# A change to a kernel

A Trainium2 kernel in Tile for eight cores. Each change is traced through the code before it is run; then its result is given, and at the end why.

## The inputs

From the reference program:

~~~python
kernel_name = 'mk_seq_preln_d1_jaxref_r4_e9ffb5'
~~~

The reference program's inputs, by name, type and shape, before any split over the cores:

~~~text
L0_attn_x: bfloat16 [2, 2048, 256]
L0_attn_Wq: bfloat16 [256, 256]
L0_attn_bq: bfloat16 [256]
L0_attn_Wk: bfloat16 [256, 256]
L0_attn_bk: bfloat16 [256]
L0_attn_Wv: bfloat16 [256, 256]
L0_attn_bv: bfloat16 [256]
L0_attn_Wo: bfloat16 [256, 256]
L0_attn_bo: bfloat16 [256]
L0_attn_decay_params: bfloat16 [16, 2]
L0_attn_mix_weights: bfloat16 [16, 2]
L0_ffn_W1: bfloat16 [1024, 256]
L0_ffn_b1: bfloat16 [1024]
L0_ffn_W2: bfloat16 [256, 1024]
L0_ffn_b2: bfloat16 [256]
~~~

## The kernel

This version passes the check below. Parts that the changes do not touch are left out, as marked.

~~~python
from concourse import mybir, bass
F = mybir.dt.float32
B = mybir.dt.bfloat16
A = mybir.AluOpType
AF = mybir.ActivationFunctionType
AX = mybir.AxisListType
ET = mybir.EngineType
PSUM = bass.MemoryType.PSUM
SHIFT = 50.0
EPS = 1e-5
SAFE_COUNT = 1024
def input_shard_spec():
    g = ("core_b", "hbm")
    return {
        "L0_attn_Wq": (g, None), "L0_attn_Wk": (g, None), "L0_attn_Wv": (g, None),
        "L0_attn_bq": (g,), "L0_attn_bk": (g,),
        "L0_attn_decay_params": (g, None), "L0_attn_mix_weights": (g, None),
    }
def kernel(tc, ins, outs):
    nc = tc.nc
    out = outs[0]
    x = ins["L0_attn_x"]
    G = [list(range(8))]
    pools = []
    def pool(**kw):
        p = tc.tile_pool(**kw)
        pools.append(p)
        return p.__enter__()
    cst = pool(name="cst", bufs=1)
    wrk = pool(name="wrk", bufs=2)
    ppool = pool(name="pp", bufs=6)
    spool = pool(name="sps", bufs=2, space=PSUM)
    opool = pool(name="ops", bufs=1, space=PSUM)
    mpool = pool(name="mps", bufs=1, space=PSUM)
    def misc(shape, dt=F, name="m"):
        return mpool.tile(shape, dt, name=name, tag="misc")
# ... lines 37 to 39 left out
        def matmul(*a, **k):
            nmm[0] += 1
            return nc.tensor.matmul(*a, **k)
        @staticmethod
        def transpose(*a, **k):
            nmm[0] += 1
            return nc.tensor.transpose(*a, **k)
    pid = nc.sync.partition_id()
    bat = (pid >> 2).with_bounds(min_val=0, max_val=1)
    xb = [cst.tile([128, 4, 256], B, name=f"xb{i}") for i in range(4)]
    xv = x.rearrange("b (n t p) c -> (b n) p t c", n=4, t=4, p=128)
    def load_x(i):
        nc.sync.dma_start(out=xb[i][:], in_=xv[bass.ds(bat * 4 + i, 1)].rearrange("o p t c -> (o p) t c"))
    def vec(name):
        return ins["L0_" + name].rearrange("(o c) -> o c", o=1)
    small = cst.tile([128, 144], B, name="small")
    brow = small[:, 0:128].rearrange("p (a c) -> p a c", a=2)
    pf = small[:, 128:144].rearrange("p (k h n) -> p k h n", k=2, h=4)
    wqkv = cst.tile([64, 3, 256], B, name="wqkv")
    load_x(0)
    for k, nm in enumerate(("decay_params", "mix_weights")):
        nc.scalar.dma_start(out=pf[:, k].rearrange("p h n -> p (h n)"),
                            in_=ins["L0_attn_" + nm].rearrange("(o h) n -> o (h n)", o=1).broadcast_to([128, 8]))
    nc.scalar.dma_start(out=wqkv[:, 1, :], in_=ins["L0_attn_Wk"][:, :])
    nc.scalar.dma_start(out=wqkv[:, 0, :], in_=ins["L0_attn_Wq"][:, :])
    nc.scalar.preload_act_table_set("natural_log_exp_and_others")
    nc.gpsimd.dma_start(out=brow[:, 1, :], in_=vec("attn_bk").broadcast_to([128, 64]))
    nc.gpsimd.dma_start(out=brow[:, 0, :], in_=vec("attn_bq").broadcast_to([128, 64]))
    nc.gpsimd.dma_start(out=wqkv[:, 2, :], in_=ins["L0_attn_Wv"][:, :])
    for i in range(1, 4):
        load_x(i)
    wo_ld = cst.tile([128, 2, 256], B, name="wo_ld")
    nc.sync.dma_start(out=wo_ld[:], in_=ins["L0_attn_Wo"].rearrange("(a p) c -> p a c", p=128))
    w1_ld = cst.tile([128, 8, 256], B, name="w1_ld")
    nc.sync.dma_start(out=w1_ld[:], in_=ins["L0_ffn_W1"].rearrange("(a p) c -> p a c", p=128))
    w2_ld = cst.tile([128, 2, 1024], B, name="w2_ld")
    nc.sync.dma_start(out=w2_ld[:], in_=ins["L0_ffn_W2"].rearrange("(a p) c -> p a c", p=128))
    borow = cst.tile([1, 256], B, name="borow")
    bvrow = cst.tile([1, 16, 16], B, name="bvrow")
    b1row = cst.tile([8, 128], B, name="b1row")
    b2row = cst.tile([1, 256], B, name="b2row")
    nc.sync.dma_start(out=borow[:], in_=vec("attn_bo"))
    nc.sync.dma_start(out=bvrow[:].rearrange("p a b -> p (a b)"), in_=vec("attn_bv"))
    nc.sync.dma_start(out=b1row[:], in_=ins["L0_ffn_b1"].rearrange("(k p) -> k p", p=128))
    nc.sync.dma_start(out=b2row[:], in_=vec("ffn_b2"))
    xres = cst.tile([128, 4, 256], B, name="xres")
# ... lines 86 to 90 left out
    ident = cst.tile([128, 128], B, name="ident")
    onesb = cst.tile([128, 512], B, name="onesb")
    epst = cst.tile([128, 1], F, name="epst")
    tio = cst.tile([128, 512], F, name="tio")
    tir = cst.tile([128, 512], F, name="tir")
    dio = cst.tile([128, 128], F, name="dio")
    dab = cst.tile([128, 128], F, name="dab")
    vaug = cst.tile([128, 16, 4, 32], B, name="vaug")
    nc.vector.memset(onesb[:], 1.0)
    nc.vector.memset(epst[:], EPS)
    nhalf = cst.tile([128, 4], F, name="nhalf")
    nc.gpsimd.memset(nhalf[:], -0.5)
    nc.gpsimd.affine_select(out=ident[:], in_=onesb[:, 0:128], pattern=[[-1, 128]], compare_op=A.is_equal,
                            fill=0.0, base=0, channel_multiplier=1)
    nc.gpsimd.iota(dio[:], pattern=[[1, 128]], base=0, channel_multiplier=-1, allow_small_or_imprecise_dtypes=True)
    nc.gpsimd.iota(tio[:], pattern=[[1, 512]], base=0, channel_multiplier=0, allow_small_or_imprecise_dtypes=True)
    nc.gpsimd.iota(tir[:], pattern=[[-1, 512]], base=512, channel_multiplier=0, allow_small_or_imprecise_dtypes=True)
    nc.vector.memset(vaug[:, :, :, 16:32], 1.0)
    qraw = [cst.tile([128, 512], B, name=f"qraw{i}") for i in range(4)]
    qup = [cst.tile([128, 512], B, name=f"qup{i}") for i in range(4)]
    qdn = [cst.tile([128, 512], B, name=f"qdn{i}") for i in range(4)]
    qdg = [cst.tile([128, 4, 512], B, name=f"qdg{i}") for i in range(4)]
    kraw = [cst.tile([128, 512], B, name=f"kraw{i}") for i in range(4)]
    k1a = [cst.tile([128, 512], B, name=f"k1a{i}") for i in range(4)]
    k1b = [cst.tile([128, 512], B, name=f"k1b{i}") for i in range(4)]
    xnT = [cst.tile([128, 2, 512], B, name=f"xnT{i}") for i in range(4)]
    ka = {}
    kb = {}
    wT = cst.tile([128, 2, 2, 4, 2, 16], B, name="wT")
    wvT = cst.tile([128, 2, 64], B, name="wvT")
    UP = cst.tile([128, 512], B, name="UP")
    DN = cst.tile([128, 512], B, name="DN")
    UPm = cst.tile([128, 512], B, name="UPm")
    C = cst.tile([128, 2], F, name="C")
    mask = cst.tile([128, 4, 128], F, name="mask")
    woT = cst.tile([128, 4, 256], B, name="woT")
    w1T = cst.tile([128, 2, 1024], B, name="w1T")
    w2T = cst.tile([128, 8, 256], B, name="w2T")
    xrb = cst.tile([128, 4, 256], F, name="xrb")
    b2b = cst.tile([128, 256], F, name="b2b")
    b1c = cst.tile([128, 8], F, name="b1c")
    bsel8 = cst.tile([8, 8, 128], B, name="bsel8")
    lnst = [cst.tile([128, 4, 6], F, name=f"lnst{i}") for i in range(4)]
    lnmv = cst.tile([128, 4, 4, 2], F, name="lnmv")
    lnrs = cst.tile([128, 4, 4], F, name="lnrs")
    xn = [cst.tile([128, 4, 256], B, name=f"xn{i}") for i in range(4)]
    def bn(i, ts):
        for t in ts:
            nc.vector.bn_stats(lnst[i][:, t, :], xb[i][:, t, :])
    def aggr(i, ts):
        for t in ts:
            nc.vector.bn_aggr(lnmv[:, i, t, :], lnst[i][:, t, :])
    def stats(i):
        bn(i, range(4))
        aggr(i, range(4))
    def rstd(i, lo=0, hi=4):
        nc.scalar.activation(lnrs[:, i, lo:hi], lnmv[:, i, lo:hi, 1], AF.Ln, bias=epst[:])
        nc.scalar.activation(lnrs[:, i, lo:hi], lnrs[:, i, lo:hi], AF.Exp, scale=-0.5)
    panchor = [None]
    def rstd_pool(i):
        nc.gpsimd.tensor_scalar(lnrs[:, i, :], lnmv[:, i, :, 1], EPS, None, A.add)
        panchor[0] = nc.gpsimd.tensor_tensor(lnrs[:, i, :], lnrs[:, i, :], nhalf[:], A.pow)
    def norm(i, ts=range(4), eng=None):
        for t in ts:
            (eng or nc.vector).tensor_scalar(xn[i][:, t, :], xb[i][:, t, :], lnmv[:, i, t, 0:1],
                                             lnrs[:, i, t:t + 1], A.subtract, A.mult)
    pcol = cst.tile([128, 8], F, name="pcol")
    mix4, qbc, kbc = pcol[:, 4:5], pcol[:, 2:3], pcol[:, 3:4]
    tails = {}
    def prep_start():
        V = nc.vector
        pr = cst.tile([128, 2, 4, 2], F, name="pr")
        dpc = cst.tile([128, 4, 2], F, name="dpc")
        mxx = cst.tile([128, 4, 1], F, name="mxx")
        mex = cst.tile([128, 4, 2], F, name="mex")
        eex = cst.tile([128, 4, 2], F, name="eex")
        msum = cst.tile([128, 4, 1], F, name="msum")
        sel8 = cst.tile([128, 8], F, name="sel8")
        sel64 = cst.tile([128, 4, 16], F, name="sel64")
        psel = cst.tile([128, 2, 8], F, name="psel")
        bsel = cst.tile([128, 2, 64], F, name="bsel")
        V.tensor_scalar(dpc[:], pf[:, 0], 0.01, 0.9999, A.max, A.min)
        nc.scalar.activation(pr[:, 0], dpc[:], AF.Ln)
        V.tensor_tensor(mxx[:], pf[:, 1, :, 0:1], pf[:, 1, :, 1:2], A.max)
        V.tensor_tensor(mex[:], pf[:, 1], mxx[:].broadcast_to([128, 4, 2]), A.subtract)
        nc.scalar.activation(eex[:], mex[:], AF.Exp)
        V.tensor_reduce(sel8[:], ident[:].rearrange("p (k d) -> p k d", d=16), AX.X, A.add)
# ... lines 178 to 188 left out
        mk8 = cst.tile([128, 4, 2, 128], F, name="mk8")
# ... lines 190 to 194 left out
        wm = opool.tile([128, 512], F, name="wm", tag="ops")
        wps = spool.tile([128, 3, 512], F, name="wps", tag="S")
# ... lines 197 to 199 left out
        for i in (1, 0, 2):
            for e in range(2):
                o = (i * 2 + e) * 64
                PE.transpose(wpb[:, o:o + 64], wqkv[:, i, e * 128:e * 128 + 128], ident[0:64, 0:64])
        for _ in range(5):
            warm(wm)
# ... lines 206 to 221 left out
        ps = spool.tile([128, 3, 512], F, name="ps0", tag="S")
        tp, kp = ps[:, 0, :].bitcast(B), ps[:, 2, :]
        tq = wps[:, 2, :].bitcast(B)
        qp = misc([128, 512], name="qp")[:]
        for t in range(4):
            for e, d in ((0, tp), (1, tq)):
                PE.transpose(d[:, t * 128:t * 128 + 128], xn[0][:, t, e * 128:e * 128 + 128], ident[:])
        for _ in range(2):
            warm(wm)
        V.tensor_tensor(bsel[:], brow[:], sel64[:].rearrange("p h d -> p (h d)").unsqueeze(1).broadcast_to(
            [128, 2, 64]), A.mult)
        V.tensor_copy(xnT[0][:, 0, :], tp[:, 0:512])
        nc.scalar.activation(xnT[0][:, 1, :], tq[:, 0:512], AF.Copy)
        V.tensor_reduce(pcol[:, 2:4], bsel[:], AX.X, A.add)
        for kind, pp in ((0, qp), (1, kp)):
            for e in range(2):
                PE.matmul(pp, lhsT=wT[:, kind, e].rearrange("p h n d -> p (h n d)"),
                          rhs=xnT[0][:, e, :], start=(e == 0), stop=(e == 1))
        nc.scalar.activation(mk8[:, 0:3], mk8[:, 0:3], AF.Exp)
        nc.gpsimd.tensor_tensor(mask[:, 0:3], mk8[:, 0:3, 0, :], mk8[:, 0:3, 1, :], A.add)
        nc.scalar.activation(qraw[0][:], qp, AF.Identity, bias=qbc)
        for n in range(2):
            nc.scalar.activation(mk8[:, 3, n], dab[:], AF.Exp, scale=pr[:, 0, 3, n:n + 1],
                                 bias=pr[:, 1, 3, n:n + 1])
        nc.gpsimd.tensor_tensor(mask[:, 3:4], mk8[:, 3:4, 0, :], mk8[:, 3:4, 1, :], A.add)
        nc.gpsimd.tensor_tensor(UPm[:], UP[:], mix4.broadcast_to([128, 512]), A.mult)
        for _ in range(4):
            warm(wm)
        bn(1, (0, 1, 2))
        V.tensor_scalar(kraw[0][:, 0:256], kp[:, 0:256], kbc, mix4, A.add, A.mult)
        diag_q(0, V, (0,))
        diag_k(0, V, (0,), (0, 2))
        diag_k(0, V, (1,), (1, 2))
        diag_q(0, V, (1,))
        def after(gi):
            if gi == 0:
                V.tensor_scalar(kraw[0][:, 256:512], kp[:, 256:512], kbc, mix4, A.add, A.mult)
                diag_k(0, V, (0,), (2, 3))
                diag_k(0, V, (1,), (2, 4))
            if gi == 1:
                diag_q(0, V, (2,))
                bn(1, (3,))
                aggr(1, range(4))
                rstd_pool(1)
            if gi == 2:
                diag_q(0, V, (3,))
                vproj(0)
            if gi == 3:
                norm(1)
            if gi < 4:
                for _ in range(3):
                    warm(wm)
            if gi == 4:
                V.tensor_tensor(qdn[0][:], qraw[0][:], DN[:], A.mult)
                step()
                step()
                drain(gi)
                bn(2, (0, 1))
                step()
                step()
                drain(gi)
            if gi == 5:
                bn(2, (2, 3))
                step()
                aggr(2, range(4))
                rstd_pool(2)
            if gi == 6:
                norm(2)
            if gi == 7:
                step()
                bn(3, range(4))
            if gi == 8:
                aggr(3, range(4))
                rstd_pool(3)
                for t in oT:
                    nc.gpsimd.memset(t[:], 0.0)
                nc.gpsimd.memset(okf[:], 1.0)
            if gi == 9:
                norm(3)
        return after
    def warm(ps, n=512):
        PE.matmul(ps[:, 0:n], lhsT=onesb[:, 0:128], rhs=onesb[:, 0:n], start=True, stop=True)
    def diag_k(i, eng, which=(0, 1), cs=(0, 4)):
        c0, c1 = cs
        kv4 = kraw[i][:].rearrange("p (a c) -> p a c", a=4)[:, c0:c1]
        if 0 in which:
            eng.tensor_tensor(k1a[i][:].rearrange("p (a c) -> p a c", a=4)[:, c0:c1], kv4,
                              DN[:, 384:512].unsqueeze(1).broadcast_to([128, c1 - c0, 128]), A.mult)
        if 1 in which:
            eng.tensor_tensor(k1b[i][:].rearrange("p (a c) -> p a c", a=4)[:, c0:c1], kv4,
                              UP[:, 0:128].unsqueeze(1).broadcast_to([128, c1 - c0, 128]), A.mult)
    def diag_q(i, eng, cs=range(4)):
        for c in cs:
            if c < 3:
                eng.tensor_tensor(qdg[i][:, c, 128 * (c + 1):512], qraw[i][:, 128 * (c + 1):512],
                                  UP[:, 0:128 * (3 - c)], A.mult)
            if c > 0:
                eng.tensor_tensor(qdg[i][:, c, 0:128 * c], qraw[i][:, 0:128 * c],
                                  DN[:, 512 - 128 * c:512], A.mult)
    def kver(i, a, m):
        d = ka if a else kb
        if (i, 0) not in d:
            t = cst.tile([128, 512], B, name=f"k{'a' if a else 'b'}{i}_0")
            nc.vector.tensor_tensor(t[:], kraw[i][:], DN[:] if a else UP[:], A.mult)
            d[i, 0] = t
        if (i, m) not in d:
            t = cst.tile([128, 512], B, name=f"k{'a' if a else 'b'}{i}_{m}")
            nc.vector.tensor_scalar(t[:], d[i, 0][:], C[:, m - 1:m], None, A.mult)
            d[i, m] = t
    def vproj(i):
        vp = misc([128, 4, 64], name="vp")
        for t in range(4):
            for e in range(2):
                PE.matmul(vp[:, t, :], lhsT=xnT[i][:, e, t * 128:t * 128 + 128], rhs=wvT[:, e, :],
                                 start=(e == 0), stop=(e == 1))
        return nc.vector.tensor_copy(vaug[:, 4 * i:4 * i + 4, :, 0:16], vp[:].rearrange("p t (h d) -> p t h d", h=4))
    def prep_k(i):
        tp = misc([128, 512], name="tp")[:].bitcast(B)
        for e in range(2):
            for t in range(4):
                o = e * 512 + t * 128
                PE.transpose(tp[:, o:o + 128], xn[i][:, t, e * 128:e * 128 + 128], ident[:])
            if e == 0:
                yield
        nc.vector.tensor_copy(xnT[i][:, 0, :], tp[:, 0:512])
        nc.vector.tensor_copy(xnT[i][:, 1, :], tp[:, 512:1024])
        yield
        pp = misc([128, 512], name="pp")[:]
        for e in range(2):
            PE.matmul(pp, lhsT=wT[:, 1, e].rearrange("p h n d -> p (h n d)"), rhs=xnT[i][:, e, :],
                             start=(e == 0), stop=(e == 1))
            if e == 0:
                yield
        t = cst.tile([128, 512], B, name=f"kb{i}_0")
        nc.vector.scalar_tensor_tensor(t[:], pp, kbc, UPm[:], A.add, A.mult)
        kb[i, 0] = t
        kver(i, False, i - 1)
        yield
        nc.vector.tensor_scalar(kraw[i][:], pp, kbc, mix4, A.add, A.mult)
        yield
        late[0] = vproj(i)
        yield
    def prep_q(i):
        pp = misc([128, 512], name="pq")[:]
        for e in range(2):
            PE.matmul(pp, lhsT=wT[:, 0, e].rearrange("p h n d -> p (h n d)"), rhs=xnT[i][:, e, :],
                             start=(e == 0), stop=(e == 1))
            if e == 0:
                yield
        nc.vector.tensor_scalar(qraw[i][:], pp, qbc, None, A.add)
        nc.vector.tensor_tensor(qup[i][:], qraw[i][:], UP[:], A.mult)
        if i < 3:
            nc.vector.tensor_tensor(qdn[i][:], qraw[i][:], DN[:], A.mult)
        with tc.issue_after(panchor[0].ins):
            diag_k(i, nc.gpsimd)
            diag_q(i, nc.gpsimd)
        with tc.issue_after(anchor[0].ins):
            for X in range(i):
                kver(X, True, i - X - 1)
            for X in range(i + 1, 4):
                kver(X, False, X - i - 1)
        yield
    quant = {}
    asum = {}
    thrs = {}
    def absum(nm, w_ld):
        w = w_ld[:].rearrange("p a b -> p (a b)")
        asum[nm] = cst.tile([128, 4], F, name="asum" + nm)
        for k in range(4):
            with tc.issue_after(late[0].ins):
                nc.vector.tensor_reduce(asum[nm][:, k:k + 1], w[:, 512 * k:512 * k + 512], AX.X, A.add,
                                        apply_absolute_value=True)
            yield
    def thresholds(nm):
        ahl = cst.tile([128, 2, 4], B, name="ahl" + nm)
        nc.vector.tensor_copy(ahl[:, 0], asum[nm][:])
        nc.vector.tensor_tensor(ahl[:, 1], asum[nm][:], ahl[:, 0], A.subtract)
        yield
        ps = misc([128, 8], name="gps")
        PE.matmul(ps[:], lhsT=onesb[:, 0:128], rhs=ahl[:].rearrange("p a b -> p (a b)"), start=True, stop=True)
        gsum = cst.tile([128, 1], F, name="gsum" + nm)
        nc.vector.tensor_reduce(gsum[:], ps[:], AX.X, A.add)
        thr = cst.tile([128, 2], F, name="thr" + nm)
        nc.vector.tensor_scalar(thr[:, 0:1], gsum[:], 0.5 / 262144.0, 0.5 * EPS, A.mult, A.add)
        nc.vector.tensor_scalar(thr[:, 1:2], thr[:, 0:1], -1.0, None, A.mult)
        thrs[nm] = thr
        yield
    def quantise(nm, w_ld):
        w = w_ld[:].rearrange("p a b -> p (a b)")
        thr = thrs[nm]
        neg = wrk.tile([128, 2048], B, name="neg", bufs=1)
        for k in range(4):
            s = slice(512 * k, 512 * k + 512)
            nc.vector.tensor_scalar(neg[:, s], w[:, s], thr[:, 1:2], None, A.is_lt)
            nc.vector.scalar_tensor_tensor(w[:, s], w[:, s], thr[:, 0:1], neg[:, s], A.is_gt, A.subtract)
            yield
        quant[nm] = w
    def prep_wo():
        wop = cst.tile([128, 2, 16, 32], B, name="wop")
        with tc.issue_after(panchor[0].ins):
            nc.gpsimd.memset(wop[:], 0.0)
        nc.gpsimd.tensor_copy(wop[:, :, :, 0:16], wo_ld[:].rearrange("p a (h d) -> p a h d", h=16))
        with tc.issue_after(panchor[0].ins):
            nc.gpsimd.tensor_copy(bsel8[:], ident[0:8, 0:8].unsqueeze(2).broadcast_to([8, 8, 128]))
        bvp = cst.tile([1, 16, 32], B, name="bvp")
        with tc.issue_after(panchor[0].ins):
            nc.gpsimd.memset(bvp[:], 0.0)
        nc.gpsimd.tensor_copy(bvp[:, :, 0:16], bvrow[:])
        yield
        ps = misc([128, 512], name="wops")[:].bitcast(B)
        for g in range(4):
            for a in range(2):
                o = g * 256 + a * 128
                PE.transpose(ps[:, o:o + 128], wop[:, a, 4 * g:4 * g + 4, :].rearrange("p h d -> p (h d)"),
                                    ident[:])
            if g == 1:
                yield
        nc.vector.tensor_copy(woT[:].rearrange("p a b -> p (a b)"), ps)
        yield
        ps = misc([128, 512], name="bps")[:]
        for g in range(4):
            PE.matmul(ps[:, g:g + 1], lhsT=bvp[:, 4 * g:4 * g + 4, :].rearrange("p h d -> p (h d)"),
                             rhs=onesb[0:1, 0:1], start=True, stop=True)
        PE.matmul(ps[:, 8:16], lhsT=b1row[:], rhs=ident[0:8, 0:8], start=True, stop=True)
        PE.matmul(ps[:, 256:512], lhsT=onesb[0:1, 0:128], rhs=b2row[:], start=True, stop=True)
        bvc = cst.tile([128, 4], B, name="bvc")
        nc.vector.tensor_copy(bvc[:], ps[:, 0:4])
        nc.vector.tensor_copy(b1c[:], ps[:, 8:16])
        nc.vector.tensor_copy(b2b[:], ps[:, 256:512])
        yield
        ps = misc([128, 256], name="bps2")[:]
        PE.matmul(ps, lhsT=onesb[0:1, 0:128], rhs=borow[:], start=True, stop=False)
        for g in range(4):
            PE.matmul(ps, lhsT=bvc[:, g:g + 1].broadcast_to([128, 128]), rhs=woT[:, g, :], start=False,
                             stop=(g == 3))
        bob = cst.tile([128, 256], F, name="bob")
        tails["bob"] = bob
        nc.vector.tensor_copy(bob[:], ps)
        for i in range(4):
            nc.gpsimd.tensor_tensor(xrb[:, i, :], xres[:, i, :], bob[:], A.add)
        yield
    def prep_w1():
        pos = quant["1"]
        for hf in range(2):
            ps = misc([128, 512], name="wtp")[:].bitcast(B)
            for k in range(8):
                PE.transpose(ps[:, k * 128:k * 128 + 128],
                                    pos[:, k * 256 + hf * 128:k * 256 + hf * 128 + 128], ident[:])
                if k == 3:
                    yield
            for k in range(2):
                nc.vector.tensor_copy(w1T[:, hf, 512 * k:512 * k + 512], ps[:, 512 * k:512 * k + 512])
            yield
    def prep_w2():
        pos = quant["2"]
        for hf in range(2):
            ps = misc([128, 512], name="wtp")[:].bitcast(B)
            for k in range(8):
                ft, dh = hf * 4 + k // 2, k % 2
                PE.transpose(ps[:, k * 128:k * 128 + 128],
                                    pos[:, dh * 1024 + ft * 128:dh * 1024 + ft * 128 + 128], ident[:])
                if k == 3:
                    yield
            for k in range(2):
                nc.vector.tensor_copy(w2T[:, hf * 4 + 2 * k:hf * 4 + 2 * k + 2, :].rearrange("p a b -> p (a b)"),
                                      ps[:, 512 * k:512 * k + 512])
            yield
    oT = [cst.tile([128, 16, 32], B, name=f"oT{i}") for i in range(2)]
    snd = [cst.tile([128, 8, 64], B, name=f"snd{i}") for i in range(4)]
    rcv = [cst.tile([128, 8, 64], B, name=f"rcv{i}") for i in range(4)]
    wgat = nc.dram_tensor("wgat", [64, 8, 768], B)
    sgat = nc.dram_tensor("sgat", [128, 8, 144], B)
    oka = cst.tile([128, 2, 4], F, name="oka")
    okg = cst.tile([128, 8, 8], B, name="okg")
    okf = cst.tile([128, 8], B, name="okf")
    fin = [cst.tile([128, 256], B, name=f"fin{i}") for i in range(4)]
    gat = [cst.tile([128, 8, 256], B, name=f"gat{i}") for i in range(4)]
    units = [(I, J, h) for I in range(4) for J in range(16) for h in range(4)]
    groups = [units[k:k + 3] for k in range(0, len(units), 3)]
    opsum = {}
    anchor = [None]
    def scores(gi, filled):
        sp = spool.tile([128, 3, 512], F, name="sp", tag="S")
        diag = {}
        if gi > 5:
            if not filled:
                warm(sp[:, 0, :])
            warm(sp[:, 1, :], 256)
        for u, (I, J, h) in enumerate(groups[gi]):
            X, c = J // 4, J % 4
            hs = slice(32 * h, 32 * h + 32)
            cs = slice(128 * c, 128 * c + 128)
            if X < I:
                PE.matmul(sp[:, u, :], lhsT=ka[X, I - X - 1][hs, cs], rhs=qup[I][hs, :], start=True, stop=True)
            elif X > I:
                PE.matmul(sp[:, u, :], lhsT=kb[X, X - I - 1][hs, cs], rhs=qdn[I][hs, :], start=True, stop=True)
            else:
                PE.matmul(sp[:, u, cs], lhsT=kraw[X][hs, cs], rhs=qraw[I][hs, cs], start=True, stop=True)
                if c < 3:
                    PE.matmul(sp[:, u, 128 * (c + 1):512], lhsT=k1a[X][hs, cs],
                                     rhs=qdg[I][hs, c, 128 * (c + 1):512], start=True, stop=True)
                if c > 0:
                    PE.matmul(sp[:, u, 0:128 * c], lhsT=k1b[X][hs, cs],
                                     rhs=qdg[I][hs, c, 0:128 * c], start=True, stop=True)
                diag.setdefault(c, []).append((u, h))
        with tc.high_priority():
            for c, lst in diag.items():
                u0, h0 = lst[0]
                n = len(lst)
                v = sp[:, u0:u0 + n, 128 * c:128 * c + 128]
                anchor[0] = nc.vector.tensor_tensor(v, v, mask[:, h0:h0 + n, :], A.mult)
        return sp
    def expo(gi, sp):
        n = len(groups[gi])
        p = ppool.tile([128, 3, 512], B, name="p")
        nc.scalar.activation(p[:, 0:n, :], sp[:, 0:n, :], AF.Exp, bias=-SHIFT)
        return p
    def pv(batch):
        for (I, J, h), p, u in batch:
            if (J, h) == (0, 0):
                opsum[I] = opool.tile([128, 512], F, name="ops")
            PE.matmul(opsum[I][32 * h:32 * h + 32, :], lhsT=vaug[:, J, h, :], rhs=p[:, u, :],
                             start=(J == 0), stop=(J == 15), skip_group_check=True)
            if (J, h) == (15, 3):
                finish_attn(I)
    def finish_attn(I):
        with tc.high_priority():
            t1 = wrk.tile([128, 16, 32], F, name="t1")
            nc.vector.transpose(t1[:].rearrange("p a b -> p (a b)"), opsum[I][:])
            rl = wrk.tile([128, 16], F, name="rl")
# ... lines 552 to 560 left out
        if I == 3:
            with tc.issue_after(snt.ins):
                check_attn(I)
            okv = cst.tile([128, 2, 4], F, name="okv")
# ... lines 565 to 570 left out
    def check_attn(I):
        t1 = t1s.pop(I)
        nc.vector.tensor_reduce(oka[:, 0, I:I + 1], t1[:, :, 0:17], AX.XY, A.add, apply_absolute_value=True)
        nc.vector.tensor_reduce(oka[:, 1, I:I + 1], t1[:, :, 16], AX.X, A.min)
    def b1_rows(hf, hp):
        PE.matmul(hp, lhsT=b1row[:], rhs=bsel8[:, 4 * hf:4 * hf + 4, :].rearrange("p a b -> p (a b)"), start=True,
                  stop=False, skip_group_check=True)
    def ffn(I, tb=None):
# ... lines 579 to 592 left out
        x1 = wrk.tile([128, 256], F, name="x1")
        nc.vector.tensor_tensor(x1[:], yp, xrb[:, I, :], A.add)
        st = wrk.tile([128, 6], F, name="st2")
        mv = wrk.tile([128, 2], F, name="mv2")
        rs = wrk.tile([128, 1], F, name="rs2")
# ... lines 598 to 602 left out
        x1b = wrk.tile([128, 256], F, name="x1b")
# ... lines 604 to 609 left out
        z = wrk.tile([128, 256], B, name="z")
# ... lines 611 to 617 left out
        zT = wrk.tile([128, 2, 128], B, name="zT")
        nc.vector.tensor_copy(zT[:].rearrange("p a b -> p (a b)"), zp[:, 0:256])
        yield
        hTs = [wrk.tile([128, 4, 128], B, name=f"hT{k}") for k in range(2)]
# ... lines 622 to 662 left out
    def safe_path():
        sp1 = tc.tile_pool(name="safe", bufs=1)
        sb = sp1.__enter__()
        sp2 = tc.tile_pool(name="safeps", bufs=1, space=PSUM)
        pp = sp2.__enter__()
        S4 = pp.tile([128, 4, 512], F, name="S4")
        T2 = [pp.tile([128, 1024], B, name=f"T2{k}") for k in range(2)]
        m0 = pp.tile([128, 512], F, name="m0")
        m1 = pp.tile([128, 512], F, name="m1")
        ival = sb.tile([128, 4], F, name="ival")
        ao = sb.tile([128, 16, 4, 4, 32], B, name="ao")
        qall = qdg[0][:].rearrange("p a c -> p (a c)")
        kall = qdg[1][:].rearrange("p a c -> p (a c)")
        dst = sb.tile([128, 2048], F, name="dst")
        e0 = sb.tile([128, 2048], F, name="e0")
# ... lines 678 to 680 left out
        pr = sb.tile([128, 2, 4, 2], F, name="pr2")
        dpc = sb.tile([128, 4, 2], F, name="dpc2")
        mxx = sb.tile([128, 4, 1], F, name="mxx2")
        mex = sb.tile([128, 4, 2], F, name="mex2")
        eex = sb.tile([128, 4, 2], F, name="eex2")
        bsel = sb.tile([128, 2, 64], F, name="bsel2")
        bcol = sb.tile([128, 2], F, name="bcol")
        rmx = sb.tile([128, 1], F, name="rmx")
        lsum = sb.tile([128, 1], F, name="lsum")
        sel64 = sb.tile([128, 4, 16], F, name="sel642")
        xt = sb.tile([128, 256], B, name="xt")
        st = sb.tile([128, 6], F, name="st3")
        mv = sb.tile([128, 2], F, name="mv3")
        rs = sb.tile([128, 1], F, name="rs3")
        x1 = sb.tile([128, 256], F, name="x13")
        z = sb.tile([128, 256], B, name="z3")
        aT = sb.tile([128, 4, 128], B, name="aT")
        zT = sb.tile([128, 2, 128], B, name="zT3")
        hT = sb.tile([128, 8, 128], B, name="hT3")
        fo = sb.tile([128, 256], B, name="fo")
        wl = sb.tile([64, 768], B, name="wl")
        sl = sb.tile([128, 144], B, name="sl")
        qit = sb.tile([128, 128], B, name="qit")
        aot = sb.tile([128, 512], B, name="aot")
        V = nc.vector
# ... lines 706 to 708 left out
        for b in range(2):
# ... lines 710 to 718 left out
            for r in range(4):
# ... lines 720 to 757 left out
                nc.gpsimd.iota(ival[:], pattern=[[-512, 4]], base=0, channel_multiplier=1,
                               allow_small_or_imprecise_dtypes=True)
                with tc.For_i(0, 16, 1) as it:
                    V.tensor_copy(qit[:], qall[:, bass.ds(it * 128, 128)])
                    for h in range(4):
                        hs = slice(32 * h, 32 * h + 32)
                        for X in range(4):
                            PE.matmul(S4[:, X, :], lhsT=qit[hs, :],
                                      rhs=kall[hs, 512 * X:512 * X + 512], start=True, stop=True)
                        for X in range(4):
                            V.tensor_scalar(dst[:, 512 * X:512 * X + 512], tio[:], ival[:, X:X + 1], None, A.subtract)
                        V.scalar_tensor_tensor(dst[:], dst[:], -1.0, dst[:], A.mult, A.max)
                        nc.scalar.activation(e0[:], dst[:], AF.Exp, scale=pr[:, 0, h, 0:1], bias=pr[:, 1, h, 0:1])
                        for k in range(2):
                            ks = slice(1024 * k, 1024 * k + 1024)
                            nc.scalar.activation(e1, dst[:, ks], AF.Exp, scale=pr[:, 0, h, 1:2],
                                                 bias=pr[:, 1, h, 1:2])
                            V.tensor_tensor(e0[:, ks], e0[:, ks], e1, A.add)
                        V.tensor_tensor(dst[:], S4[:].rearrange("p a c -> p (a c)"), e0[:], A.mult)
                        V.tensor_reduce(rmx[:], dst[:], AX.X, A.max)
                        V.tensor_scalar(rmx[:], rmx[:], -1.0, None, A.mult)
                        nc.scalar.activation(pb, dst[:], AF.Exp, bias=rmx[:], accum_out=lsum[:])
                        V.reciprocal(lsum[:], lsum[:])
                        for t in range(16):
                            PE.transpose(T2[t // 8][:, (t % 8) * 128:(t % 8) * 128 + 128],
                                         pb[:, t * 128:t * 128 + 128], ident[:])
                        for k in range(2):
                            V.tensor_copy(pT[:, 8 * k:8 * k + 8, :].rearrange("p a c -> p (a c)"), T2[k][:])
# ... lines 786 to 788 left out
                        V.tensor_scalar(ao[:, bass.ds(it, 1), r, h, 0:16].rearrange("p o d -> p (o d)"), m0[:, 0:16],
                                        lsum[:], None, A.mult)
                    V.tensor_scalar(ival[:], ival[:], 128.0, None, A.add)
            with tc.For_i(0, 16, 1) as it:
                nc.sync.dma_start(out=xt[:], in_=x[b, bass.ds(it * 128, 128), :])
                V.tensor_copy(aot[:], ao[:, bass.ds(it, 1)].rearrange("p o r h d -> p (o r h d)"))
                for r in range(4):
                    PE.transpose(T2[0][:, r * 128:r * 128 + 128], aot[:, r * 128:r * 128 + 128], ident[:])
                V.tensor_copy(aT[:].rearrange("p a c -> p (a c)"), T2[0][:, 0:512])
                for r in range(4):
# ... lines 799 to 804 left out
                nc.scalar.activation(rs[:], rs[:], AF.Exp, scale=-0.5)
                V.tensor_scalar(z[:], x1[:], mv[:, 0:1], rs[:], A.subtract, A.mult)
                for e in range(2):
                    PE.transpose(T2[1][:, e * 128:e * 128 + 128], z[:, e * 128:e * 128 + 128], ident[:])
                V.tensor_copy(zT[:].rearrange("p a c -> p (a c)"), T2[1][:, 0:256])
                for ft in range(8):
# ... lines 811 to 814 left out
                for ft in range(8):
                    o = S4[:, ft // 4, (ft % 4) * 128:(ft % 4) * 128 + 128]
                    V.tensor_scalar(hT[:, ft, :], o, b1c[:, ft:ft + 1], 0.0, A.add, A.max)
                for ft in range(8):
                    PE.matmul(m1[:, 0:256], lhsT=hT[:, ft, :], rhs=w2T[:, ft, :], start=(ft == 0), stop=(ft == 7))
                V.tensor_tensor(x1[:], x1[:], b2b[:], A.add)
                V.tensor_tensor(fo[:], m1[:, 0:256], x1[:], A.add)
                nc.sync.dma_start(out=out[b, bass.ds(it * 128, 128), :], in_=fo[:])
        sp2.__exit__(None, None, None)
        sp1.__exit__(None, None, None)
    with tc.collective(replica_groups=G, shared_outs=[t[:] for t in rcv + gat + [okg]] + [wgat[:, :, :], sgat[:, :, :]], sems=12) as cc, \
            tc.manual_schedule(engines={ET.PE, ET.Activation}):
        dv = tc.manual_schedule(engines={ET.DVE, ET.Pool})
        dv.__enter__()
        after = prep_start()
        late = [None]
        def chain():
            for g in (prep_k(1), prep_k(2), prep_k(3), prep_q(1), thresholds("1"), thresholds("2"), prep_wo(), prep_q(2),
                      prep_w1(), prep_w2(), prep_q(3)):
                yield from g
        def side_chain():
            for nm, w_ld in (("1", w1_ld), ("2", w2_ld)):
                yield from absum(nm, w_ld)
            for nm, w_ld in (("1", w1_ld), ("2", w2_ld)):
                while nm not in thrs:
                    yield
                yield from quantise(nm, w_ld)
        side = side_chain()
        bg = chain()
        done = {"bg": False}
        filled = [False]
        def step():
            filled[0] = False
            if not done["bg"]:
                try:
                    n0 = nmm[0]
                    next(bg)
                    filled[0] = nmm[0] > n0
                    return
                except StopIteration:
                    done["bg"] = True
            while ready:
                try:
                    n0 = nmm[0]
                    next(ready[0])
                    filled[0] = nmm[0] > n0
                    return
                except StopIteration:
                    ready.pop(0)
# ... lines 864 to 868 left out
        def drain(gi):
            while waiting and waiting[0][0] <= gi - 2:
                pvq.extend(waiting.pop(0)[1])
            if len(pvq) >= 4:
                b = pvq[:4]
                del pvq[:4]
                pv(b)
                for (I, J, h), _, _ in b:
                    if (J, h) == (15, 3):
                        fin_step[I] = gi
        for gi in range(ng):
# ... lines 880 to 887 left out
            if gi == 11:
                dv.__exit__(None, None, None)
            sp = scores(gi, filled[0])
            p = expo(gi, sp)
# ... lines 892 to 897 left out
            for I, s in fin_step.items():
                if gi == s + 3:
                    with tc.issue_after(anchor[0].ins):
                        check_attn(I)
            for I, s in list(fin_step.items()):
                if gi >= s + 4:
                    ready.append(ffn(I))
                    del fin_step[I]
            if gi < 2:
                warm(misc([128, 512], name="wmi"))
                continue
            if gi >= 5:
                step()
            if gi >= 9:
                next(side, None)
        for _, l in waiting:
            pvq.extend(l)
        while pvq:
            b = pvq[:4]
            del pvq[:4]
            pv(b)
        for g in ready:
            for _ in g:
                pass
        for _ in range(3):
            pools.pop().__exit__(None, None, None)
        tpool = pool(name="tps", bufs=1, space=PSUM)
        tb = [tpool.tile([128, 512], F, name=f"tb{k}") for k in range(6)]
        for _ in range(10):
# ... lines 927 to 929 left out
        okp = tb[5][0:1, 0:8]
        PE.matmul(okp, lhsT=onesb[:, 0:1], rhs=okg[:, :, 0], start=True, stop=True)
        oki = cst.tile([1, 1], mybir.dt.int32, name="oki")
        okr = cst.tile([1, 1], F, name="okr")
        nc.vector.tensor_reduce(okr[:], okp, AX.X, A.add)
        nc.vector.tensor_copy(oki[:], okr[:])
    while len(pools) > 1:
        pools.pop().__exit__(None, None, None)
    safe = nc.values_load(oki[0:1, 0:1], min_val=0, max_val=1024)
    with tc.If(safe < SAFE_COUNT):
        safe_path()
    pools.pop().__exit__(None, None, None)
~~~

## The check

Each version is built for the chip and then run in the instruction-level simulator with its race detector on. The run must end, and the outputs must be finite and agree with the reference within bounds. A version can fail by a data race, a semaphore race, a deadlock, NaN or inf, wrong values, a read of memory that it has not written, or a refusal by the build. The simulator fills memory that was never written with NaN and refuses most reads of bytes that still belong to an earlier tile. Tile gives a tile its slot at its first write; tiles of one tag take their slots in the order in which the code first writes them, while other ready work may be reordered; a deadlock over slots is found when the kernel is built.

## Change 1, to the kernel above

~~~diff
--- before.py
+++ after.py
@@ -100,6 +100,8 @@
     nc.vector.memset(epst[:], EPS)
     nhalf = cst.tile([128, 4], F, name="nhalf")
     nc.gpsimd.memset(nhalf[:], -0.5)
+    neg1 = cst.tile([128, 1], B, name="neg1")
+    nc.gpsimd.memset(neg1[:], -1.0)
     nc.gpsimd.affine_select(out=ident[:], in_=onesb[:, 0:128], pattern=[[-1, 128]], compare_op=A.is_equal,
                             fill=0.0, base=0, channel_multiplier=1)
     nc.gpsimd.iota(dio[:], pattern=[[1, 128]], base=0, channel_multiplier=-1, allow_small_or_imprecise_dtypes=True)
@@ -268,6 +270,7 @@
                 vproj(0)
             if gi == 3:
                 norm(1)
+                pool_wo()
             if gi < 4:
                 for _ in range(3):
                     warm(wm)
@@ -285,14 +288,18 @@
                 step()
                 aggr(2, range(4))
                 rstd_pool(2)
+                absw("1", w1_ld, qdg[3], range(4))
             if gi == 6:
                 norm(2)
+                diag_k(1, nc.gpsimd)
             if gi == 7:
                 step()
                 bn(3, range(4))
             if gi == 8:
                 aggr(3, range(4))
                 rstd_pool(3)
+                absw("2", w2_ld, qdg[2], range(4))
+                nc.gpsimd.tensor_copy(bsel8[:], ident[0:8, 0:8].unsqueeze(2).broadcast_to([8, 8, 128]))
                 for t in oT:
                     nc.gpsimd.memset(t[:], 0.0)
                 nc.gpsimd.memset(okf[:], 1.0)
@@ -373,7 +380,8 @@
         if i < 3:
             nc.vector.tensor_tensor(qdn[i][:], qraw[i][:], DN[:], A.mult)
         with tc.issue_after(panchor[0].ins):
-            diag_k(i, nc.gpsimd)
+            if i > 1:
+                diag_k(i, nc.gpsimd)
             diag_q(i, nc.gpsimd)
         with tc.issue_after(anchor[0].ins):
             for X in range(i):
@@ -382,52 +390,58 @@
                 kver(X, False, X - i - 1)
         yield
     quant = {}
-    asum = {}
     thrs = {}
-    def absum(nm, w_ld):
+    wabs = {}
+    def absw(nm, w_ld, buf, ks):
         w = w_ld[:].rearrange("p a b -> p (a b)")
-        asum[nm] = cst.tile([128, 4], F, name="asum" + nm)
+        wabs[nm] = buf[:].rearrange("p a b -> p (a b)")
+        for k in ks:
+            c = slice(512 * k, 512 * k + 512)
+            nc.gpsimd.tensor_tensor(wabs[nm][:, c], w[:, c], neg1[:, 0:1].broadcast_to([128, 512]), A.mult)
+            nc.gpsimd.tensor_tensor(wabs[nm][:, c], wabs[nm][:, c], w[:, c], A.max)
+    def thresholds(nm):
+        ps = misc([128, 512], name="gps")
         for k in range(4):
-            with tc.issue_after(late[0].ins):
-                nc.vector.tensor_reduce(asum[nm][:, k:k + 1], w[:, 512 * k:512 * k + 512], AX.X, A.add,
-                                        apply_absolute_value=True)
-            yield
-    def thresholds(nm):
-        ahl = cst.tile([128, 2, 4], B, name="ahl" + nm)
-        nc.vector.tensor_copy(ahl[:, 0], asum[nm][:])
-        nc.vector.tensor_tensor(ahl[:, 1], asum[nm][:], ahl[:, 0], A.subtract)
-        yield
-        ps = misc([128, 8], name="gps")
-        PE.matmul(ps[:], lhsT=onesb[:, 0:128], rhs=ahl[:].rearrange("p a b -> p (a b)"), start=True, stop=True)
+            PE.matmul(ps[:], lhsT=onesb[:, 0:128], rhs=wabs[nm][:, 512 * k:512 * k + 512], start=(k == 0),
+                      stop=(k == 3))
+            if k == 1:
+                yield
         gsum = cst.tile([128, 1], F, name="gsum" + nm)
         nc.vector.tensor_reduce(gsum[:], ps[:], AX.X, A.add)
         thr = cst.tile([128, 2], F, name="thr" + nm)
         nc.vector.tensor_scalar(thr[:, 0:1], gsum[:], 0.5 / 262144.0, 0.5 * EPS, A.mult, A.add)
         nc.vector.tensor_scalar(thr[:, 1:2], thr[:, 0:1], -1.0, None, A.mult)
         thrs[nm] = thr
+        if nm == "1":
+            w = w1_ld[:].rearrange("p a b -> p (a b)")
+            for k in range(4):
+                c = slice(512 * k, 512 * k + 512)
+                neg = wrk.tile([128, 512], B, name="negp")
+                nc.gpsimd.tensor_tensor(neg[:], w[:, c], thr[:, 1:2].broadcast_to([128, 512]), A.is_lt)
+                nc.gpsimd.tensor_tensor(w[:, c], w[:, c], thr[:, 0:1].broadcast_to([128, 512]), A.is_gt)
+                nc.gpsimd.tensor_tensor(w[:, c], w[:, c], neg[:], A.subtract)
+            quant[nm] = w
         yield
     def quantise(nm, w_ld):
         w = w_ld[:].rearrange("p a b -> p (a b)")
         thr = thrs[nm]
-        neg = wrk.tile([128, 2048], B, name="neg", bufs=1)
         for k in range(4):
-            s = slice(512 * k, 512 * k + 512)
-            nc.vector.tensor_scalar(neg[:, s], w[:, s], thr[:, 1:2], None, A.is_lt)
-            nc.vector.scalar_tensor_tensor(w[:, s], w[:, s], thr[:, 0:1], neg[:, s], A.is_gt, A.subtract)
+            c = slice(512 * k, 512 * k + 512)
+            neg = wrk.tile([128, 512], B, name="neg")
+            with tc.issue_after(anchor[0].ins):
+                nc.vector.tensor_scalar(neg[:], w[:, c], thr[:, 1:2], None, A.is_lt)
+            yield
+            nc.vector.scalar_tensor_tensor(w[:, c], w[:, c], thr[:, 0:1], neg[:], A.is_gt, A.subtract)
             yield
         quant[nm] = w
+    wop = cst.tile([128, 2, 16, 32], B, name="wop")
+    bvp = cst.tile([1, 16, 32], B, name="bvp")
+    def pool_wo():
+        nc.gpsimd.memset(wop[:], 0.0)
+        nc.gpsimd.tensor_copy(wop[:, :, :, 0:16], wo_ld[:].rearrange("p a (h d) -> p a h d", h=16))
+        nc.gpsimd.memset(bvp[:], 0.0)
+        nc.gpsimd.tensor_copy(bvp[:, :, 0:16], bvrow[:])
     def prep_wo():
-        wop = cst.tile([128, 2, 16, 32], B, name="wop")
-        with tc.issue_after(panchor[0].ins):
-            nc.gpsimd.memset(wop[:], 0.0)
-        nc.gpsimd.tensor_copy(wop[:, :, :, 0:16], wo_ld[:].rearrange("p a (h d) -> p a h d", h=16))
-        with tc.issue_after(panchor[0].ins):
-            nc.gpsimd.tensor_copy(bsel8[:], ident[0:8, 0:8].unsqueeze(2).broadcast_to([8, 8, 128]))
-        bvp = cst.tile([1, 16, 32], B, name="bvp")
-        with tc.issue_after(panchor[0].ins):
-            nc.gpsimd.memset(bvp[:], 0.0)
-        nc.gpsimd.tensor_copy(bvp[:, :, 0:16], bvrow[:])
-        yield
         ps = misc([128, 512], name="wops")[:].bitcast(B)
         for g in range(4):
             for a in range(2):
@@ -829,17 +843,10 @@
         after = prep_start()
         late = [None]
         def chain():
-            for g in (prep_k(1), prep_k(2), prep_k(3), prep_q(1), thresholds("1"), thresholds("2"), prep_wo(), prep_q(2),
-                      prep_w1(), prep_w2(), prep_q(3)):
+            for g in (prep_k(1), prep_k(2), prep_k(3), thresholds("1"), prep_q(1), thresholds("2"), prep_wo(), prep_q(2),
+                      prep_w1(), prep_q(3), prep_w2()):
                 yield from g
-        def side_chain():
-            for nm, w_ld in (("1", w1_ld), ("2", w2_ld)):
-                yield from absum(nm, w_ld)
-            for nm, w_ld in (("1", w1_ld), ("2", w2_ld)):
-                while nm not in thrs:
-                    yield
-                yield from quantise(nm, w_ld)
-        side = side_chain()
+        side = quantise("2", w2_ld)
         bg = chain()
         done = {"bg": False}
         filled = [False]
@@ -908,7 +915,7 @@
                 continue
             if gi >= 5:
                 step()
-            if gi >= 9:
+            if gi >= 28:
                 next(side, None)
         for _, l in waiting:
             pvq.extend(l)
~~~

### Trace

1. The hunks, in order.
 - `neg1`, a new [128,1] bf16 constant, is set to -1.0 on gpsimd.
 - `after(3)` adds `pool_wo()`.
 - `after(5)` adds `absw("1", ..., qdg[3], range(4))`, and `after(6)` adds `diag_k(1, nc.gpsimd)`.
 - `after(8)` adds `absw("2", ..., qdg[2], range(4))` and the `bsel8` copy.
 - `prep_q` skips `diag_k` for i = 1.
 - `absum` is replaced by `absw`. `thresholds` sums by four PE matmuls into misc tile `gps` [128,512] F, and for "1" quantises on gpsimd with tag `negp`.
 - `quantise` uses a [128,512] `neg` and yields twice per slice.
 - `prep_wo` loses its gpsimd lines and its first `yield`.
 - `chain` is reordered. `side` becomes `quantise("2", w2_ld)`, first advanced at `gi >= 28` rather than 9.

2. `neg1` is memset before any `absw`. `neg1[:, 0:1].broadcast_to([128, 512])` has the form of `mix4.broadcast_to([128, 512])` in the printed `UPm` line, and every operand is in SBUF, so the PSUM ban on GpSimd is not touched. Does w·(-1), then max with w, give |w|? A sign change is exact in bf16, so yes.

3. `pool_wo` at gi 3 writes `wop` and `bvp` in full by memset, then fills 0:16. Its sources `wo_ld` and `bvrow` come from the sync loads at the top. The names `wop` and `bvp` are bound in the kernel body before `prep_start()` runs. `prep_wo` reads the same tiles later, so the first read follows the writes.

4. Who writes `kraw[1]` before `diag_k(1)` at gi 6? `prep_k` has six yields: first transposes, copies, first matmul, `kb`, `kraw`, `vproj`. `after(4)` takes four steps, reaching `kb`; the step in `after(5)` writes `kraw[1]`. The read in `after(6)` comes after it. Closed.

5. The borrowed buffers. `qdg[3]` holds |w1| from gi 5, is read by `thresholds("1")`, and is overwritten by `diag_q(3)` in `prep_q(3)`, later in the chain. `qdg[2]` holds |w2| from gi 8, is read by `thresholds("2")`, and is overwritten in `prep_q(2)`, also later. Tile records these write-after-read dependencies. All 2048 columns are written, as k runs 0..3 over 512 each.

6. The `gps` sum: 512 fp32 columns are 2048 bytes, exactly one bank. `start=(k == 0)` and `stop=(k == 3)` bracket one group. After k = 1 the generator yields, and the score matmuls between use tag S or ops, which are other live tiles and so other banks. The Trainium skill's PSUM page limits `first_mm` clearing to the bank written, so the partial sum survives. Reducing 512 columns gives the sum of 128·2048 = 262144 magnitudes, matching the constant. Values agree.

7. The gpsimd quantiser for w1: `neg` = (w < -thr), w = (w > thr), w = w - `neg`. The first comparison reads w before the second overwrites it, so each slice becomes +1, 0 or -1. `negp` has two slots of 1 KiB and each trip finishes with its tile, so rotation closes. The former `neg` took 4 KiB; the two new tags take 2 KiB each, so there is no growth there. `quant["1"]` is set before the final yield of `thresholds("1")`, well before `prep_w1`.

8. Does the reordered chain still deliver `prep_q(1)` in time? Printed steps: four at gi 4; two at gi 5 (`after` and loop), total 6; one at gi 6, total 7; two at gi 7, total 9; then one per group, so the total is gi + 2 from gi 7 on. Three `prep_k` take 18 yields, and `thresholds("1")` takes 2, steps 19 and 20. `prep_q(1)` takes steps 21 and 22, ending at gi 20. Group 21 is units 63 to 65; unit 64 is I = 1, J = 0, reading `ka[0, 0]`. It was made at gi 20, with no trip to spare. This also shows that the hidden loop lines cannot be removing steps before this point.

9. Is `quant["2"]` set before `prep_w2` looks it up? The yields ahead of `prep_w2` are `prep_k` 18, `thresholds("1")` 2, `prep_q(1)` 2, `thresholds("2")` 2, `prep_wo` 4 (g == 1, `woT`, bps, bps2), `prep_q(2)` 2, `prep_w1` 4, `prep_q(3)` 2. The total is 36. Because `yield from` runs straight into the next generator, step 37 executes `pos = quant["2"]`. With total gi + 2, step 37 falls at gi = 35.

10. The side trips: `next(side, None)` at gi 28 yields after k = 0 `is_lt`, gi 29 after the k = 0 subtract, gi 30 and 31 for k = 1, gi 32 and 33 for k = 2, gi 34 and 35 for k = 3. The statement `quant[nm] = w` stands after the loop, so it runs only on the ninth call, at gi 36. At gi 35 `step()` stands above `next(side, None)`, so at the lookup only seven side trips have been made. The dictionary has key "1" only.

11. Does the older count resolve differently? Before the change, `absum` used gi 9 to 16, `thrs["1"]` appeared at step 22 (gi 20), quantising "1" took gi 20 to 23 and "2" gi 24 to 27, so `quant["2"]` was set at gi 28. `prep_w1` began at step 32, gi 30, and `prep_w2` later still. The same counting leaves that version sound, so the method agrees with the passing code. The new ordering loses that slack by starting at gi 28 and doubling the yields.

12. Could hidden lines rescue it? Parts of the loop are left out (880 to 887 and 892 to 897). An extra step there would only bring `prep_w2` earlier; an extra side advance would help, but none is printed. The printed `step()` advances `bg` unconditionally while it is unfinished.

13. Weighing: buffers, values and PSUM banks close. The printed schedule reaches `quant["2"]` one group early, giving a missing-key error while the kernel is being traced, before any instruction runs. That is met on every schedule and would stop the build. The residual doubt is a one-trip margin with some loop lines left out.

Verdict before the run: the build refuses it (chance of passing: 27 in 100).

### Result

The version was refused by the build.

~~~text
AssertionError: tensor_tensor on nc.gpsimd: max with in0 dt.bfloat16, in1 dt.bfloat16 and out dt.bfloat16 has no Pool-engine datapath: with a floating-point out the Pool engine runs only pow, or add, subtract and mult on floating-point inputs (neuron-cc: NCC_IBIR766 "the Pool engine only supports pow/add/subtract/mult for float TensorTensor", or NCC_IXCG966 / NCC_IXCG083 when in0 is a 32- or 64-bit integer); use nc.vector.tensor_tensor
~~~

## Trying a fix

The message refuses a gpsimd `tensor_tensor` with `max` and bf16 on all three operands: Pool has only pow, add, subtract and mult for a floating-point output. That is the second added line in `absw`, first traced in `after(5)`; the `mult` above it is allowed. The same slip stands in `thresholds("1")`, where gpsimd takes `is_lt` and `is_gt` into bf16 tiles. These comparisons and `max` can go to Vector, while `mult` and `subtract` can stay on Pool. A second fault waits behind it, as steps 9 and 10 of the trace count: `prep_w2` looks up `quant["2"]` at gi 35, but from gi 28 the ninth side call comes at gi 36. Finishing `side` before the lookup serves whatever the left-out loop lines add, which a changed start number would not.

~~~diff
--- before.py
+++ after.py
@@ -399,5 +399,5 @@
             c = slice(512 * k, 512 * k + 512)
             nc.gpsimd.tensor_tensor(wabs[nm][:, c], w[:, c], neg1[:, 0:1].broadcast_to([128, 512]), A.mult)
-            nc.gpsimd.tensor_tensor(wabs[nm][:, c], wabs[nm][:, c], w[:, c], A.max)
+            nc.vector.tensor_tensor(wabs[nm][:, c], wabs[nm][:, c], w[:, c], A.max)
     def thresholds(nm):
         ps = misc([128, 512], name="gps")
@@ -418,6 +418,6 @@
                 c = slice(512 * k, 512 * k + 512)
                 neg = wrk.tile([128, 512], B, name="negp")
-                nc.gpsimd.tensor_tensor(neg[:], w[:, c], thr[:, 1:2].broadcast_to([128, 512]), A.is_lt)
-                nc.gpsimd.tensor_tensor(w[:, c], w[:, c], thr[:, 0:1].broadcast_to([128, 512]), A.is_gt)
+                nc.vector.tensor_scalar(neg[:], w[:, c], thr[:, 1:2], None, A.is_lt)
+                nc.vector.tensor_scalar(w[:, c], w[:, c], thr[:, 0:1], None, A.is_gt)
                 nc.gpsimd.tensor_tensor(w[:, c], w[:, c], neg[:], A.subtract)
             quant[nm] = w
@@ -488,4 +488,6 @@
             yield
     def prep_w2():
+        for _ in side:
+            pass
         pos = quant["2"]
         for hf in range(2):
~~~

No printed gpsimd `tensor_tensor` is left with a comparison or `max`, and the values stay the same: an exact absolute value and codes of +1, 0 or -1. Draining `side` sets `quant["2"]` before its lookup, and `thrs["2"]` exists since about gi 22. New waits cross between Vector and Pool in program order, so they form no cycle, and no tile is added. What remains is a build rule on another moved Pool line, or a schedule effect of the left-out lines. Chance of passing: 80 in 100.

The patched version passed the check.

The pass confirms that the Pool form was the refusal. The patched version, not run on a chip, cures it. It gives up part of the change: `max` and w1's comparisons run on Vector. The drain of `side` was not tested alone. "A second fault waits behind it" should read likely: it takes for granted that the left-out loop lines advance neither `side` nor the chain. At the counted pace, the drain emits w2's last subtract at gi 35, the same group as before, but from `step()` and so ahead of the printed `next(side, None)`; only the assignment of `quant["2"]` comes one group earlier.

## Why change 1 failed

The deciding rule is the build's own list of Pool operations for a floating-point `tensor_tensor`; where an operand lies and whether the result is exact do not enter into it. Before the change, the printed Pool calls of this kind were mult, add and pow, and Vector did the absolute sums and the comparisons.

The lookup of `quant["2"]` has another rule: a generator's assignment after its last `yield` needs one more call. Before the change that call came at gi 28, ahead of `prep_w2`.

On a chip. The build refuses this version, so no program exists and nothing reaches a chip.

The trace in hindsight. The refusal was foreseen for the wrong cause: step 13 has a missing `quant["2"]` key stop the build, but tracing already ends in `absw`.

Step 2 clears the max on the PSUM ban and exact values, without testing the operation. Step 7 clears `is_lt` and `is_gt` on values and slot rotation, with the same gap.

Step 1's "`prep_wo` loses its gpsimd lines" is too broad: the `xrb` add on gpsimd stays.

The counts in steps 9 and 10 hold on the printed lines. The key fault was never reached in a run, and it rests on the left-out loop lines adding nothing. The patched version drains `side` before the lookup, so its pass does not settle that doubt.

Step 8's remark that the hidden loop lines cannot be removing steps did not follow from the kernel that had passed: there `prep_q(1)` ended at step 20, gi 18, with two groups to spare. The patched version, which keeps the new order up to `prep_q(1)` and passes, supports it.

To carry over. When elementwise work moves from `nc.vector` to `nc.gpsimd.tensor_tensor`, check each ALU operation, with its input and output dtypes, against the Pool list: with a floating-point output, max, is_lt and is_gt lie outside it. Legal memory and exact values do not answer that question.
